# A change to a kernel

A Trainium2 kernel in raw Bass. Each change is traced through the code before it is run; then its result is given, and at the end why.

## The inputs

The reference program's inputs, by name, type and shape:

~~~text
L0_attn_x: float32 [4, 1024, 128]
L0_attn_Wqkv_w: float32 [384, 128]
L0_attn_Wqkv_b: float32 [384]
L0_attn_gn_w: float32 [128]
L0_attn_gn_b: float32 [128]
L0_attn_out_w: float32 [128, 128]
L0_attn_out_b: float32 [128]
L0_ffn_router_w: float32 [16, 128]
L0_ffn_bias: float32 [16]
L0_ffn_gate_w: float32 [16, 128, 128]
L0_ffn_up_w: float32 [16, 128, 128]
L0_ffn_down_w: float32 [16, 128, 128]
L0_ffn_sh_gate_w: float32 [128, 256]
L0_ffn_sh_up_w: float32 [128, 256]
L0_ffn_sh_down_w: float32 [256, 128]
~~~

## The kernel

This version passes the check below. Parts that the changes do not touch are left out, as marked.

~~~python
from contextlib import ExitStack
import concourse.bass as bass
from concourse import mybir
F32 = mybir.dt.float32
F32R = mybir.dt.float32r
U32 = mybir.dt.uint32
ALU = mybir.AluOpType
ACT = mybir.ActivationFunctionType
AX = mybir.AxisListType
P = 128
HEAD = 4
EPS = 1e-5
# ... lines 13 to 15 left out
SHARED = 2
BLOCK = 512
TILES = BLOCK // P
NEAR_ZERO = 2.0 ** -24
def macaron_kernel(nc, x, Wqkv_w, Wqkv_b, gn_w, gn_b, out_w, out_b, router_w, bias,
                   gate_w, up_w, down_w, sh_gate_w, sh_up_w, sh_down_w, out):
    BATCH, SEQ, D = x.shape
    E = router_w.shape[0]
    UNITS = SHARED + E
    PAIR = 2 * UNITS
    BT = SEQ // P
    NBLK = BATCH * SEQ // BLOCK
    STEPS = 2 * NBLK
# ... lines 29 to 39 stand in the diff
    ctx = ExitStack()
    with ctx:
        def sb(name, shape, dt=F32):
            return ctx.enter_context(nc.sbuf_tensor(name, shape, dt))
        def pb(name):
            return ctx.enter_context(nc.psum_tensor(name, [P, 512], F32))
        def sem(name):
            return ctx.enter_context(nc.semaphore(name))
        X = sb("X", [P, BATCH * BT, P])
        W_in = sb("W_in", [P, UNITS, 3, P])
        W_hi = sb("W_hi", [P, UNITS, 3, P], F32R)
        W_lo = sb("W_lo", [P, UNITS, 3, P], F32R)
# ... lines 52 to 68 stand in the diff
        sil = sb("sil", [P, TILES, E])
        rcl = sb("rcl", [P, TILES, E])
        score = sb("score", [P, TILES, E])
        sel = sb("sel", [P, TILES, E])
# ... lines 73 to 94 left out
        ident = sb("ident", [P, P])
        half = sb("half", [P, BT])
        before = sb("before", [P, TILES, GROUPS, GROUPS])
# ... lines 98 to 100 left out
        R_in = sb("R_in", [E, P])
        RT_hi = sb("RT_hi", [P, E], F32R)
        RT_lo = sb("RT_lo", [P, E], F32R)
        ebias = sb("ebias", [P, TILES, E])
        Wq = sb("Wq", [P, P + 1])
        Wk_in = sb("Wk_in", [P, P])
        Wv_in = sb("Wv_in", [P, P])
        Wo_in = sb("Wo_in", [P, P])
# ... lines 109 to 111 left out
        bk = sb("bk", [P, 1])
        bvb = sb("bvb", [P, P])
        bob = sb("bob", [P, P])
        gw = sb("gw", [P, 1])
# ... lines 116 to 124 stand in the diff
        s_row = sb("s_row", [P, P])
        nmu = sb("nmu", [P, 1])
        P1 = sb("P1", [P, P])
# ... lines 128 to 143 left out
        gms = sb("gms", [P, 1])
        gsh = sb("gsh", [P, 1])
# ... lines 146 to 150 left out
        gateP = [pb("gateP0"), pb("gateP1")]
        upP = [pb("upP0"), pb("upP1")]
        yP = pb("yP")
        prepP = pb("prepP")
        backP = pb("backP")
        attP = pb("attP")
# ... lines 157 to 168 stand in the diff
        xt_done, xt_hi_ready, xt_lo_ready = sem("xt_done"), sem("xt_hi_ready"), sem("xt_lo_ready")
        logits_done, silu_route, route_seq = sem("logits_done"), sem("silu_route"), sem("route_seq")
        norm_seq = sem("norm_seq")
        z_ready, row_added = sem("z_ready"), sem("row_added")
        ct_done, ct_ready, ct_stored = sem("ct_done"), sem("ct_ready"), sem("ct_stored")
        cb_in = [sem(f"cb_in{i}") for i in range(E // ESEM)]
        stored = sem("stored")
        att_seq = sem("att_seq")
# ... lines 177 to 189 stand in the diff
            sp.dma_start(W_in[:, 0:SHARED, 2, :],
                         sh_down_w.rearrange("(s f) d -> f s d", s=SHARED)).then_inc(w_in[0], 16)
            for g in range(E // ESEM):
                for i, w in enumerate((gate_w, up_w, down_w)):
                    sp.dma_start(W_in[:, SHARED + g * ESEM:SHARED + (g + 1) * ESEM, i, :],
                                 w[g * ESEM:(g + 1) * ESEM].rearrange("e k m -> k e m")
                                 ).then_inc(w_in[1 + g], 16)
                if g == 0:
                    sp.dma_start(X[:, TILES:BT, :], x_v[0][:, TILES:BT, :]).then_inc(x_rest, 16)
            for b in range(1, BATCH):
                sp.dma_start(X[:, b * BT:(b + 1) * BT, :], x_v[b]).then_inc(x_rest, 16)
            def spread_weights(t, first):
                sp.wait_ge(ct_ready, t + 1)
                sp.dma_start(combT[bass.ds(t, 1)].rearrange("o e n -> (o e) n"),
                             CT[:, :]).then_inc(ct_stored, 16)
# ... lines 205 to 211 stand in the diff
            def store(t):
                sp.wait_ge(x_updated, t + 1)
                blk = t - NBLK
                dst = out_v[bass.ds(blk // 2, 1), bass.ds(blk % 2, 1)]
                sp.dma_start(dst.rearrange("b h p j d -> (b h p) j d"),
                             X[:, bass.ds(blk * TILES, TILES), :]).then_inc(stored, 16)
            spread_weights(0, True)
            with sp.Fori(1, NBLK + 1) as t:
                spread_weights(t, False)
            with sp.Fori(NBLK + 1, STEPS) as t:
                spread_weights(t, False)
                store(t - 1)
            store(STEPS - 1)
# ... lines 225 to 249 stand in the diff
            pool.memset(Gc[:, :], 0.0).then_inc(const_seq, 1)
            pool.iota(enum[:, :, :, :], pattern=[[0, TILES], [1, E], [0, TOP_K]], base=0,
                      channel_multiplier=0, allow_small_or_imprecise_dtypes=True).then_inc(const_seq, 1)
            pool.wait_ge(const_seq, 9)
            pool.affine_select(out=before[:, :, :, :], in_=before[:, :, :, :], compare_op=ALU.is_ge,
                               fill=0.0, base=-1, pattern=[[0, TILES], [1, GROUPS], [-1, GROUPS]],
                               channel_multiplier=0).then_inc(const_seq, 1)
            heads = blk1[:, :].rearrange("p (h c) -> p h c", c=HEAD)
            pool.affine_select(out=heads, in_=heads, compare_op=ALU.is_ge, fill=0.0, base=0,
                               pattern=[[-HEAD, P // HEAD], [0, HEAD]],
                               channel_multiplier=1).then_inc(const_seq, 1)
            pool.wait_ge(const_seq, 11)
# ... lines 262 to 297 stand in the diff
            with pool.Fori(ATT0, ATT1) as p:
                pair(p, False, True, False)
            with pool.Fori(ATT1, LAST) as p:
                pair(p, False, False, False)
            pair(LAST, False, False, True)
        @block.tensor
        def _(pe):
            def product(dst, hi_w, lo_w, hi_x, lo_x, start, stop):
                pe.matmul(dst, hi_w, hi_x, start=start, stop=False)
                pe.matmul(dst, lo_w, hi_x, start=False, stop=False)
                return pe.matmul(dst, hi_w, lo_x, start=False, stop=stop)
            def down(n, u, t):
                w = u % UNITS
# ... lines 311 to 318 stand in the diff
                    mm = pe.transpose(backP[:, j * P:(j + 1) * P], YT[:, j * P:(j + 1) * P], ident[:, :])
                mm.then_inc(y_back, 1)
            def transpose_next(t):
                pe.wait_ge(xn_ready, t + 1)
                for j in range(TILES):
                    mm = pe.transpose(prepP[:, j * P:(j + 1) * P], XN[:, j, :], ident[:, :])
                mm.then_inc(xt_done, 1)
            def logits(t, q):
                pe.wait_ge(xt_lo_ready, t + 1)
                for j in range(TILES):
                    hi, lo = XT_hi[:, q, j * P:(j + 1) * P], XT_lo[:, q, j * P:(j + 1) * P]
                    mm = product(prepP[:, j * E:(j + 1) * E], hi, lo, RT_hi[:, :], RT_lo[:, :], True, True)
                mm.then_inc(logits_done, 1)
            def transpose_weights(t):
                pe.wait_ge(route_seq, ROUTE_OPS * (t + 1))
                for j in range(TILES):
                    mm = pe.transpose(prepP[0:E, j * P:(j + 1) * P], comb[:, j, :], ident[:, :])
                mm.then_inc(ct_done, 1)
            def attention_stage(u, b):
                v = ATT_OPS * b
# ... lines 339 to 345 stand in the diff
                        mm = pe.transpose(attP[:, j * P:(j + 1) * P], XA[:, g * TILES + j, 0:P], ident[:, :])
                    mm.then_inc(att_pe, 1)
                if u == 16:
                    pe.wait_ge(att_act, 6 * b + 2)
                    for j in range(BT):
                        mm = pe.matmul(attP[:, 0:P + 1], XA[:, j, 0:P], XA[:, j, :],
                                       start=(j == 0), stop=(j == BT - 1))
# ... lines 353 to 368 stand in the diff
                if u == 24:
# ... lines 370 to 391 stand in the diff
                        mm = pe.matmul(attP[:, j * P:(j + 1) * P], XAT[:, g * TILES + j, :], Bm[:, :],
                                       start=True, stop=True)
                    mm.then_inc(att_pe, 1)
            def pair(p, first, attention, last):
                n, t0 = PAIR * p, 2 * p
                for u in range(PAIR + (LAG if last else 0)):
                    w, s = u % UNITS, u // UNITS
                    if u < PAIR:
                        if first and u < UNITS:
# ... lines 401 to 415 stand in the diff
                        if w == 7:
                            logits(t0 + s + 1, (s + 1) % 2)
                        if w == 16:
# ... lines 419 to 433 stand in the diff
            with pe.Fori(ATT1, LAST) as p:
                pair(p, False, False, False)
            pair(LAST, False, False, True)
            transpose_back(STEPS - 1)
        @block.scalar
        def _(act):
            def split_high(unit):
                if unit == 0:
                    act.wait_ge(w_in[0], 48)
                if unit >= SHARED and (unit - SHARED) % ESEM == 0:
                    act.wait_ge(w_in[1 + (unit - SHARED) // ESEM], 48)
                act.copy(W_hi[:, unit, :, :], W_in[:, unit, :, :]).then_inc(w_hi_done, 1)
# ... lines 446 to 451 stand in the diff
            def route_silu(t):
                act.wait_ge(route_seq, ROUTE_OPS * t + 3)
                act.activation(sil[:, :, :], lg[:, :, :], ACT.Silu).then_inc(silu_route, 1)
            def copy_weights(t):
                act.wait_ge(ct_done, t + 1)
                if not (isinstance(t, int) and t == 0):
# ... lines 458 to 463 stand in the diff
                    act.copy(XAT[:, g * TILES:(g + 1) * TILES, :], attP[:, :]).then_inc(att_act, 1)
                if u == 17:
                    act.wait_ge(att_pe, 12 * b + 3)
                    act.copy(GS[:, :], attP[:, 0:P + 1]).then_inc(att_act, 1)
                if u == 23:
                    act.wait_ge(att_pe, 12 * b + 6)
                    act.copy(AT[:, :], attP[:, 0:P + 1]).then_inc(att_act, 1)
                    act.copy(Am[:, :], attP[:, 2 * P:3 * P]).then_inc(att_act, 1)
                if u == 30:
                    act.wait_ge(att_pe, 12 * b + 10)
                    act.copy(Bm[:, :], attP[:, 0:P]).then_inc(att_act, 1)
            def pair(p, first, attention, last):
                n, t0 = PAIR * p, 2 * p
                for u in range(PAIR + (LAG + 1 if last else 0)):
                    w, s = u % UNITS, u // UNITS
                    if w == LAG and not (first and s == 0):
                        copy_y(t0 + s - 1)
                    if u < PAIR:
                        act.wait_ge(gate_done, n + u + 1)
                        if not (first and u < 2):
                            act.wait_ge(mul_done, n + u - 1)
                        act.activation(S[:, u % 2, :], gateP[u % 2][:, :], ACT.Silu).then_inc(silu_done, 1)
                    if first and u + LAG < UNITS:
                        split_high(u + LAG)
                    if u <= PAIR and not (first and u == 0):
                        v = u - 1
# ... lines 490 to 500 stand in the diff
                            route_silu(t0 + s + 1)
                        if w == 17:
# ... lines 503 to 518 stand in the diff
            with act.Fori(ATT1, LAST) as p:
                pair(p, False, False, False)
# ... lines 521 to 533 stand in the diff
                dve.wait_ge(seq, base + 3)
                dve.tensor_tensor(var_out, tmp[:, 3, :], tmp[:, 4, :], ALU.add).then_inc(seq, 1)
            def stats(t, blk):
                for j in range(TILES):
# ... lines 538 to 551 stand in the diff
                                  ALU.subtract).then_inc(xt_lo_ready, 1)
            G16 = TILES * GROUPS
            def route(t, part):
                base = ROUTE_OPS * t
                sel4 = sel[:, :, :].rearrange("p t (g i) -> p (t g) i", i=PER_GROUP)
                if part == 0:
                    dve.wait_ge(logits_done, t + 1)
                    flat = prepP[:, 0:TILES * E]
# ... lines 560 to 618 left out
                if part == 5:
                    for j in range(TILES):
                        ins = dve.max(top8[:, j, :], masked[:, j, :])
                    ins.then_inc(route_seq, 1)
                if part == 6:
                    for j in range(TILES):
                        ins = dve.max_index(idx8[:, j, :], top8[:, j, :], masked[:, j, :])
# ... lines 626 to 646 left out
            def residual(t, blk):
                dve.wait_ge(y_back, t + 1)
                xb = X[:, bass.ds(blk * TILES, TILES), :].rearrange("p j d -> p (j d)")
                dve.scalar_tensor_tensor(xb, backP[:, :], 0.5, xb, ALU.mult,
                                         ALU.add).then_inc(x_updated, 1)
            def attention_stage(u, b):
                v = ATT_OPS * b
                if 6 < u <= 9 or u == 10:
# ... lines 655 to 657 left out
                    for j in (j0, j0 + 1):
                        ins = dve.bn_stats(ast[:, j, :], X[:, bass.ds(b * BT + j, 1), :]
# ... lines 660 to 675 stand in the diff
                                      ALU.mult).then_inc(att_seq, 1)
                    dve.tensor_scalar(Gc[:, P:P + 1], GS[:, P:P + 1], 1.0 / SEQ, None, ALU.mult)
                    dve.tensor_scalar(nmu[:, :], GS[:, P:P + 1], -1.0 / SEQ / SEQ, None, ALU.mult)
# ... lines 679 to 685 stand in the diff
                                             ALU.mult, ALU.add).then_inc(att_seq, 1)
                    dve.scalar_tensor_tensor(Gc[:, 0:P], attP[:, 2 * P:3 * P], nmu[:, :], Gn[:, :],
                                             ALU.mult, ALU.add).then_inc(att_seq, 1)
                if u == 21:
# ... lines 690 to 696 stand in the diff
                    dve.wait_ge(att_act, 6 * b + 5)
                    dve.tensor_tensor(quad[:, :], attP[:, 0:P], AT[:, 0:P], ALU.mult).then_inc(att_seq, 1)
# ... lines 699 to 711 stand in the diff
                    dve.wait_ge(att_pe, 12 * b + 9)
# ... lines 713 to 726 stand in the diff
                    dve.tensor_scalar(zb[:, :], ones[:, :], z1[:, :], None, ALU.mult).then_inc(att_seq, 1)
                if u == 30:
                    dve.wait_ge(att_pe, 12 * b + 10)
                    dve.wait_ge(att_act, 6 * b + 6)
                    dve.tensor_tensor(brow[:, :], attP[:, P:2 * P], bob[:, :], ALU.add).then_inc(att_seq, 1)
# ... lines 732 to 738 stand in the diff
                    g = (u - 32) // 2
                    xb = X[:, bass.ds(b * BT + g * TILES, TILES), :].rearrange("p j d -> p (j d)")
# ... lines 741 to 782 stand in the diff
                            route(t, w - 8)
                    if attention:
# ... lines 785 to 798 stand in the diff
                route(0, part)
            pair(0, True, False, False)
            with dve.Fori(ATT0, ATT1) as p:
                pair(p, False, True, False)
# ... lines 803 to 808 stand in the diff
        "L0_ffn_up_w", "L0_ffn_down_w", "L0_ffn_sh_gate_w", "L0_ffn_sh_up_w", "L0_ffn_sh_down_w"]
_OUTS = [((4, 1024, 128), "float32")]
# ... lines 811 to 828 left out
~~~

## The check

Each version is built for the chip and then run in the instruction-level simulator with its race detector on. The run must end, and the outputs must be finite and agree with the reference within bounds. A version can fail by a data race, a semaphore race, a deadlock, NaN or inf, wrong values, a read of memory that it has not written, or a refusal by the build. The simulator fills memory that was never written with NaN and refuses most reads of bytes that still belong to an earlier tile.

## Change 1, to the kernel above

~~~diff
--- before.py
+++ after.py
@@ -29,11 +29,15 @@
     PAIRS = STEPS // 2
     LAST = PAIRS - 1
     ATT0, ATT1 = 1, BATCH + 1
-    LAG = 3
+    LAG = 4
+    SUS = 3
+    SLOTS = 4
+    POOL_WEIGHTED = (9, 11, 13, 15)
     ESEM = 4
     ROUTE_OPS = 27
+    IDENT_AT = 4
     CONSTS = 12
-    ATT_OPS = 21
+    ATT_OPS = 20
     assert D == P and BT * P == SEQ and NBLK == 2 * BATCH and E == GROUPS * PER_GROUP
     x_v = x.rearrange("b (p j) d -> b p j d", j=BT)
     out_v = out.rearrange("b (p h j) d -> b h p j d", h=2, j=TILES)
@@ -52,17 +56,18 @@
         XT_hi = sb("XT_hi", [P, 2, BLOCK], F32R)
         XT_lo = sb("XT_lo", [P, 2, BLOCK], F32R)
         S = sb("S", [P, 2, BLOCK])
-        SU = sb("SU", [P, 2, BLOCK])
-        A = sb("A", [P, 3, BLOCK])
-        A_hi = sb("A_hi", [P, 3, BLOCK], F32R)
-        A_lo = sb("A_lo", [P, 3, BLOCK], F32R)
+        SU = sb("SU", [P, SUS, BLOCK])
+        A = sb("A", [P, SLOTS, BLOCK])
+        A_hi = sb("A_hi", [P, SLOTS, BLOCK], F32R)
+        A_lo = sb("A_lo", [P, SLOTS, BLOCK], F32R)
         CB = sb("CB", [P, E, BLOCK])
         YT = sb("YT", [P, BLOCK])
         bst = sb("bst", [P, TILES, 6])
         parts = sb("parts", [P, 5, TILES])
-        mean = sb("mean", [P, TILES])
+        nmean = sb("nmean", [P, TILES])
         vareps = sb("vareps", [P, TILES])
         rstd = sb("rstd", [P, TILES])
+        shift = sb("shift", [P, TILES])
         XN = sb("XN", [P, TILES, P])
         lg = sb("lg", [P, TILES, E])
         near = sb("near", [P, TILES, E])
@@ -116,9 +121,10 @@
         gb = sb("gb", [P, 1])
         ast = sb("ast", [P, BT, 6])
         aparts = sb("aparts", [P, 5, BT])
-        amean = sb("amean", [P, BT])
+        anmean = sb("anmean", [P, BT])
         avar = sb("avar", [P, BT])
         arstd = sb("arstd", [P, BT])
+        ashift = sb("ashift", [P, BT])
         XA = sb("XA", [P, BT, P + 1])
         XAT = sb("XAT", [P, BT, P])
         GS = sb("GS", [P, P + 1])
@@ -157,12 +163,13 @@
         combT = nc.dram_tensor("combT", [STEPS, E, BLOCK], F32, kind="Internal").ap()
         x_first, x_rest = sem("x_first"), sem("x_rest")
         w_in = [sem(f"w_in{i}") for i in range(1 + E // ESEM)]
-        small_in = sem("small_in")
+        router_in, small_in = sem("router_in"), sem("small_in")
         const_seq = sem("const_seq")
         w_hi_done, w_lo_done = sem("w_hi_done"), sem("w_lo_done")
         setup_psum, setup_sb = sem("setup_psum"), sem("setup_sb")
         gate_done, up_done, down_done = sem("gate_done"), sem("up_done"), sem("down_done")
-        silu_done, mul_done, weighted = sem("silu_done"), sem("mul_done"), sem("weighted")
+        silu_done, mul_done = sem("silu_done"), sem("mul_done")
+        weighted, pool_weighted = sem("weighted"), sem("pool_weighted")
         high_done, low_done = sem("high_done"), sem("low_done")
         y_copied, y_back, x_updated = sem("y_copied"), sem("y_back"), sem("x_updated")
         stats_seq, rstd_ready, xn_ready = sem("stats_seq"), sem("rstd_ready"), sem("xn_ready")
@@ -177,13 +184,21 @@
         att_pow = sem("att_pow")
         att_pe = sem("att_pe")
         att_act = sem("att_act")
+        xa_ready = sem("xa_ready")
         attended = sem("attended")
         block = ctx.enter_context(nc.Block())
-        def mod(p, m):
-            return p % m
+        VE = E - len(POOL_WEIGHTED)
+        POOLED = len(POOL_WEIGHTED)
+        def weighted_by(step, w):
+            if w in POOL_WEIGHTED:
+                return pool_weighted, POOLED * step + POOL_WEIGHTED.index(w) + 1
+            return weighted, VE * step + sum(v not in POOL_WEIGHTED for v in range(SHARED, w + 1))
         @block.sync
         def _(sp):
             sp.dma_start(X[:, 0:TILES, :], x_v[0][:, 0:TILES, :]).then_inc(x_first, 16)
+            sp.dma_start(R_in[:, :], router_w).then_inc(router_in, 16)
+            sp.dma_start(ebias[:, :, :], bias.unsqueeze(0).unsqueeze(0).broadcast_to([P, TILES, E])
+                         ).then_inc(router_in, 16)
             for i, w in enumerate((sh_gate_w, sh_up_w)):
                 sp.dma_start(W_in[:, 0:SHARED, i, :],
                              w.rearrange("d (s f) -> d s f", s=SHARED)).then_inc(w_in[0], 16)
@@ -205,7 +220,7 @@
                 sp.wait_ge(ct_stored, 16 * (t + 1))
                 for g in range(E // ESEM):
                     if not first:
-                        sp.wait_ge(weighted, E * (t - 1) + (g + 1) * ESEM)
+                        sp.wait_ge(high_done, UNITS * (t - 1) + SHARED + (g + 1) * ESEM)
                     src = combT[bass.ds(t, 1), g * ESEM:(g + 1) * ESEM, :]
                     sp.dma_start(CB[:, g * ESEM:(g + 1) * ESEM, :],
                                  src.broadcast_to([P, ESEM, BLOCK])).then_inc(cb_in[g], 16)
@@ -225,25 +240,24 @@
             sp.wait_ge(stored, 16 * NBLK)
         @block.gpsimd
         def _(pool):
-            for dst, src in ((R_in[:, :], router_w),
-                             (Wq[:, 0:P], Wqkv_w[0:P]),
-                             (Wq[:, P:P + 1], Wqkv_b[0:P].unsqueeze(1)),
-                             (Wk_in[:, :], Wqkv_w[P:2 * P]),
-                             (Wv_in[:, :], Wqkv_w[2 * P:3 * P]),
-                             (Wo_in[:, :], out_w),
-                             (bk[:, :], Wqkv_b[P:2 * P].unsqueeze(1)),
-                             (gw[:, :], gn_w.unsqueeze(1)),
-                             (gb[:, :], gn_b.unsqueeze(1)),
-                             (bvb[:, :], Wqkv_b[2 * P:3 * P].unsqueeze(0).broadcast_to([P, P])),
-                             (bob[:, :], out_b.unsqueeze(0).broadcast_to([P, P])),
-                             (ebias[:, :, :], bias.unsqueeze(0).unsqueeze(0).broadcast_to([P, TILES, E]))):
-                pool.dma_start(dst, src).then_inc(small_in, 16)
+            def split_low(unit):
+                pool.wait_ge(w_hi_done, unit + 1)
+                pool.tensor_tensor(W_lo[:, unit, :, :], W_in[:, unit, :, :],
+                                   W_hi[:, unit, :, :].bitcast(F32),
+                                   ALU.subtract).then_inc(w_lo_done, 1)
+            def step_rstd(t):
+                pool.wait_ge(stats_seq, 4 * (t + 1))
+                pool.tensor_tensor(rstd[:, :], vareps[:, :], half[:, 0:TILES],
+                                   ALU.pow).then_inc(rstd_ready, 1)
+                pool.wait_ge(rstd_ready, 2 * t + 1)
+                pool.tensor_tensor(shift[:, :], nmean[:, :], rstd[:, :], ALU.mult).then_inc(rstd_ready, 1)
             pool.memset(ident[:, :], 0.0).then_inc(const_seq, 1)
             pool.memset(half[:, :], -0.5).then_inc(const_seq, 1)
             pool.memset(ones[:, :], 1.0).then_inc(const_seq, 1)
             pool.wait_ge(const_seq, 1)
             pool.affine_select(out=ident[:, :], in_=ident[:, :], compare_op=ALU.not_equal, fill=1.0,
                                base=0, pattern=[[-1, P]], channel_multiplier=1).then_inc(const_seq, 1)
+            step_rstd(0)
             pool.memset(before[:, :, :, :], 1.0).then_inc(const_seq, 1)
             pool.memset(XA[:, :, :], 1.0).then_inc(const_seq, 1)
             pool.memset(blk1[:, :], 1.0).then_inc(const_seq, 1)
@@ -262,36 +276,34 @@
             pool.affine_select(out=heads, in_=heads, compare_op=ALU.is_ge, fill=0.0, base=HEAD - 1,
                                pattern=[[HEAD, P // HEAD], [0, HEAD]],
                                channel_multiplier=-1).then_inc(const_seq, 1)
-            def split_low(unit):
-                pool.wait_ge(w_hi_done, unit + 1)
-                pool.tensor_tensor(W_lo[:, unit, :, :], W_in[:, unit, :, :],
-                                   W_hi[:, unit, :, :].bitcast(F32),
-                                   ALU.subtract).then_inc(w_lo_done, 1)
-            def step_rstd(t):
-                pool.wait_ge(stats_seq, 4 * (t + 1))
-                pool.tensor_tensor(rstd[:, :], vareps[:, :], half[:, 0:TILES],
-                                   ALU.pow).then_inc(rstd_ready, 1)
             def pair(p, first, attention, last):
                 n = PAIR * p
                 for u in range(PAIR):
                     w, s = u % UNITS, u // UNITS
                     if first and u + LAG < UNITS:
                         split_low(u + LAG)
+                    if w in POOL_WEIGHTED:
+                        pool.wait_ge(mul_done, n + u + 1)
+                        pool.wait_ge(cb_in[(w - SHARED) // ESEM], 16 * (2 * p + s + 1))
+                        pool.tensor_tensor(A[:, u % SLOTS, :], SU[:, u % SUS, :], CB[:, w - SHARED, :],
+                                           ALU.mult).then_inc(pool_weighted, 1)
                     if w == 1 and not (last and s == 1):
                         step_rstd(2 * p + s + 1)
                     if attention and u == 10:
                         pool.wait_ge(att_seq, ATT_OPS * (p - ATT0) + 4)
                         pool.tensor_tensor(arstd[:, :], avar[:, :], half[:, :],
                                            ALU.pow).then_inc(att_pow, 1)
+                        pool.wait_ge(att_pow, 3 * (p - ATT0) + 1)
+                        pool.tensor_tensor(ashift[:, :], anmean[:, :], arstd[:, :],
+                                           ALU.mult).then_inc(att_pow, 1)
                     if attention and u == 28:
-                        pool.wait_ge(att_seq, ATT_OPS * (p - ATT0) + 16)
+                        pool.wait_ge(att_seq, ATT_OPS * (p - ATT0) + 15)
                         pool.tensor_tensor(grstd[:, :], gvar[:, :], half[:, 0:1],
                                            ALU.pow).then_inc(att_pow, 1)
                     pool.wait_ge(high_done, n + u + 1)
-                    pool.tensor_tensor(A_lo[:, u % 3, :], A[:, u % 3, :],
-                                       A_hi[:, u % 3, :].bitcast(F32),
+                    pool.tensor_tensor(A_lo[:, u % SLOTS, :], A[:, u % SLOTS, :],
+                                       A_hi[:, u % SLOTS, :].bitcast(F32),
                                        ALU.subtract).then_inc(low_done, 1)
-            step_rstd(0)
             for unit in range(LAG):
                 split_low(unit)
             pair(0, True, False, False)
@@ -311,8 +323,8 @@
                 if w == 0 and not (isinstance(t, int) and t == 0):
                     pe.wait_ge(y_copied, t)
                 pe.wait_ge(low_done, n + u + 1)
-                product(yP[:, :], W_hi[:, w, 2, :], W_lo[:, w, 2, :], A_hi[:, u % 3, :],
-                        A_lo[:, u % 3, :], w == 0, w == UNITS - 1).then_inc(down_done, 1)
+                product(yP[:, :], W_hi[:, w, 2, :], W_lo[:, w, 2, :], A_hi[:, u % SLOTS, :],
+                        A_lo[:, u % SLOTS, :], w == 0, w == UNITS - 1).then_inc(down_done, 1)
             def transpose_back(t):
                 pe.wait_ge(y_copied, t + 1)
                 for j in range(TILES):
@@ -339,7 +351,7 @@
                 if u in (12, 14):
                     g = (u - 12) // 2
                     if g == 0:
-                        pe.wait_ge(att_seq, v + 5)
+                        pe.wait_ge(xa_ready, b + 1)
                     else:
                         pe.wait_ge(att_act, 6 * b + 1)
                     for j in range(TILES):
@@ -353,16 +365,16 @@
                     mm.then_inc(att_pe, 1)
                 if u == 18:
                     pe.wait_ge(att_act, 6 * b + 3)
-                    pe.wait_ge(att_seq, v + 6)
+                    pe.wait_ge(att_seq, v + 5)
                     pe.matmul(attP[:, 0:P], GS[:, 0:P], WvT[:, :], start=True, stop=True)
                     pe.matmul(attP[:, P:2 * P], s_row[:, :], WvT[:, :], start=True, stop=True)
                     pe.matmul(attP[:, 2 * P:3 * P], s_row[:, :], ident[:, :],
                               start=True, stop=True).then_inc(att_pe, 1)
                 if u == 20:
-                    pe.wait_ge(att_seq, v + 9)
+                    pe.wait_ge(att_seq, v + 8)
                     pe.matmul(attP[:, 0:P], WkT[:, :], P1[:, :], start=True, stop=True).then_inc(att_pe, 1)
                 if u == 22:
-                    pe.wait_ge(att_seq, v + 11)
+                    pe.wait_ge(att_seq, v + 10)
                     pe.matmul(attP[:, 0:P + 1], Mm[:, :], Wq[:, :], start=True, stop=True)
                     pe.matmul(attP[:, 2 * P:3 * P], Wq[:, 0:P], Mm[:, :],
                               start=True, stop=True).then_inc(att_pe, 1)
@@ -370,22 +382,22 @@
                     pe.wait_ge(att_act, 6 * b + 5)
                     pe.matmul(attP[:, 0:P + 1], Am[:, :], Gc[:, :], start=True, stop=True).then_inc(att_pe, 1)
                 if u == 26:
-                    pe.wait_ge(att_seq, v + 13)
+                    pe.wait_ge(att_seq, v + 12)
                     pe.matmul(attP[:, 2 * P:2 * P + 1], blkm[:, :], chmean[:, :],
                               start=True, stop=True).then_inc(att_pe, 1)
                 if u == 27:
-                    pe.wait_ge(att_seq, v + 15)
+                    pe.wait_ge(att_seq, v + 14)
                     pe.matmul(attP[:, 3 * P:3 * P + 1], blkm[:, :], dev2[:, :],
                               start=True, stop=True).then_inc(att_pe, 1)
                 if u == 29:
-                    pe.wait_ge(att_seq, v + 20)
+                    pe.wait_ge(att_seq, v + 19)
                     pe.matmul(attP[:, 0:P], ATs[:, :], WoT[:, :], start=True, stop=True)
                     pe.matmul(attP[:, P:2 * P], zb[:, :], WoT[:, :], start=True, stop=True).then_inc(att_pe, 1)
                 if u in (31, 33):
                     g = (u - 31) // 2
                     if g == 0:
                         pe.wait_ge(att_act, 6 * b + 6)
-                        pe.wait_ge(att_seq, v + 21)
+                        pe.wait_ge(att_seq, v + 20)
                     else:
                         pe.wait_ge(attended, 2 * b + 1)
                     for j in range(TILES):
@@ -401,15 +413,18 @@
                             pe.wait_ge(w_lo_done, u + 1)
                         if w == 0:
                             pe.wait_ge(xt_lo_ready, t0 + s + 1)
-                        if not (first and u < 2):
-                            pe.wait_ge(mul_done, n + u - 1)
-                        for i, (dst, done) in enumerate(((gateP[u % 2], gate_done), (upP[u % 2], up_done))):
+                        for i, (dst, done, left) in enumerate(((gateP[u % 2], gate_done, silu_done),
+                                                               (upP[u % 2], up_done, mul_done))):
+                            if not (first and u < 2):
+                                pe.wait_ge(left, n + u - 1)
                             product(dst[:, :], W_hi[:, w, i, :], W_lo[:, w, i, :], XT_hi[:, s, :],
                                     XT_lo[:, s, :], True, True).then_inc(done, 1)
                     if not (first and u < LAG):
                         down(n, u - LAG, t0 + (u - LAG) // UNITS)
                     if w == 5 and not (first and s == 0):
                         transpose_back(t0 + s - 1)
+                    if first and u == 3:
+                        transpose_weights(0)
                     if not (last and s >= 1):
                         if w == 4:
                             transpose_next(t0 + s + 1)
@@ -419,15 +434,16 @@
                             transpose_weights(t0 + s + 1)
                     if attention:
                         attention_stage(u, p - ATT0)
-            pe.wait_ge(const_seq, CONSTS)
+            pe.wait_ge(const_seq, IDENT_AT)
+            pe.wait_ge(router_in, 32)
+            pe.transpose(attP[:, 3 * P:3 * P + E], R_in[:, :], ident[0:E, 0:E]).then_inc(setup_psum, 1)
             transpose_next(0)
-            pe.wait_ge(small_in, 16 * 12)
+            pe.wait_ge(setup_sb, 2)
+            logits(0, 0)
+            pe.wait_ge(small_in, 16 * 10)
             for i, w in enumerate((Wk_in, Wv_in, Wo_in)):
-                pe.transpose(attP[:, i * P:(i + 1) * P], w[:, :], ident[:, :])
-            pe.transpose(attP[:, 3 * P:3 * P + E], R_in[:, :], ident[0:E, 0:E]).then_inc(setup_psum, 1)
-            pe.wait_ge(setup_sb, 5)
-            logits(0, 0)
-            transpose_weights(0)
+                mm = pe.transpose(attP[:, i * P:(i + 1) * P], w[:, :], ident[:, :])
+            mm.then_inc(setup_psum, 1)
             pair(0, True, False, False)
             with pe.Fori(ATT0, ATT1) as p:
                 pair(p, False, True, False)
@@ -446,6 +462,13 @@
             def copy_y(t):
                 act.wait_ge(down_done, UNITS * (t + 1))
                 act.copy(YT[:, :], yP[:, :]).then_inc(y_copied, 1)
+            def normalise(t, blk):
+                act.wait_ge(rstd_ready, 2 * (t + 1))
+                for j in range(TILES):
+                    ins = act.activation(XN[:, j, :], X[:, bass.ds(blk * TILES + j, 1), :]
+                                         .rearrange("p o d -> p (o d)"), ACT.Identity,
+                                         scale=rstd[:, j:j + 1], bias=shift[:, j:j + 1])
+                ins.then_inc(xn_ready, 1)
             def next_high(t, q):
                 act.wait_ge(xt_done, t + 1)
                 act.copy(XT_hi[:, q, :], prepP[:, :]).then_inc(xt_hi_ready, 1)
@@ -458,6 +481,15 @@
                     act.wait_ge(ct_stored, 16 * t)
                 act.copy(CT[:, :], prepP[0:E, :]).then_inc(ct_ready, 1)
             def attention_stage(u, b):
+                if u in (11, 12):
+                    if u == 11:
+                        act.wait_ge(att_pow, 3 * b + 2)
+                    for j in range(TILES * (u - 11), TILES * (u - 10)):
+                        ins = act.activation(XA[:, j, 0:P], X[:, bass.ds(b * BT + j, 1), :]
+                                             .rearrange("p o d -> p (o d)"), ACT.Identity,
+                                             scale=arstd[:, j:j + 1], bias=ashift[:, j:j + 1])
+                    if u == 12:
+                        ins.then_inc(xa_ready, 1)
                 if u in (13, 15):
                     g = (u - 13) // 2
                     act.wait_ge(att_pe, 12 * b + 1 + g)
@@ -490,11 +522,15 @@
                         if v % UNITS < SHARED:
                             act.wait_ge(mul_done, n + v + 1)
                         else:
-                            act.wait_ge(weighted, E * t0 + v // UNITS * E + v % UNITS - SHARED + 1)
-                        if not (first and v < 3):
-                            act.wait_ge(down_done, n + v - 2)
-                        act.copy(A_hi[:, v % 3, :], A[:, v % 3, :]).then_inc(high_done, 1)
+                            act.wait_ge(*weighted_by(t0 + v // UNITS, v % UNITS))
+                        if not (first and v < SLOTS):
+                            act.wait_ge(down_done, n + v + 1 - SLOTS)
+                        act.copy(A_hi[:, v % SLOTS, :], A[:, v % SLOTS, :]).then_inc(high_done, 1)
+                    if first and u == 4:
+                        copy_weights(0)
                     if not (last and s >= 1):
+                        if w == 2:
+                            normalise(t0 + s + 1, 2 * ((p + s) % BATCH) + (1 - s))
                         if w == 5:
                             next_high(t0 + s + 1, (s + 1) % 2)
                         if w == 9:
@@ -503,16 +539,30 @@
                             copy_weights(t0 + s + 1)
                     if attention:
                         attention_stage(u, p - ATT0)
+            for dst, src in ((Wq[:, 0:P], Wqkv_w[0:P]),
+                             (Wq[:, P:P + 1], Wqkv_b[0:P].unsqueeze(1)),
+                             (Wk_in[:, :], Wqkv_w[P:2 * P]),
+                             (Wv_in[:, :], Wqkv_w[2 * P:3 * P]),
+                             (Wo_in[:, :], out_w),
+                             (bk[:, :], Wqkv_b[P:2 * P].unsqueeze(1)),
+                             (gw[:, :], gn_w.unsqueeze(1)),
+                             (gb[:, :], gn_b.unsqueeze(1)),
+                             (bvb[:, :], Wqkv_b[2 * P:3 * P].unsqueeze(0).broadcast_to([P, P])),
+                             (bob[:, :], out_b.unsqueeze(0).broadcast_to([P, P]))):
+                act.dma_start(dst, src).then_inc(small_in, 16)
+            normalise(0, 0)
             next_high(0, 0)
             act.wait_ge(setup_psum, 1)
+            act.copy(RT_hi[:, :], attP[:, 3 * P:3 * P + E]).then_inc(setup_sb, 1)
+            for unit in range(SHARED):
+                split_high(unit)
+            act.wait_ge(setup_psum, 2)
             act.copy(WkT[:, :], attP[:, 0:P]).then_inc(setup_sb, 1)
             act.copy(WvT[:, :], attP[:, P:2 * P]).then_inc(setup_sb, 1)
             act.copy(WoT[:, :], attP[:, 2 * P:3 * P]).then_inc(setup_sb, 1)
-            act.copy(RT_hi[:, :], attP[:, 3 * P:3 * P + E]).then_inc(setup_sb, 1)
-            for unit in range(LAG):
+            route_silu(0)
+            for unit in range(SHARED, LAG):
                 split_high(unit)
-            route_silu(0)
-            copy_weights(0)
             pair(0, True, False, False)
             with act.Fori(ATT0, ATT1) as p:
                 pair(p, False, True, False)
@@ -521,13 +571,13 @@
             pair(LAST, False, False, True)
         @block.vector
         def _(dve):
-            def merge_stats(seq, base, halves, mean_out, var_out, tmp):
+            def merge_stats(seq, base, halves, nmean_out, var_out, tmp):
                 dve.wait_ge(seq, base + 1)
                 dve.tensor_tensor(tmp[:, 0, :], halves[:, :, 1], halves[:, :, 4], ALU.add)
                 dve.tensor_tensor(tmp[:, 1, :], halves[:, :, 1], halves[:, :, 4], ALU.subtract)
                 dve.tensor_tensor(tmp[:, 2, :], halves[:, :, 2], halves[:, :, 5], ALU.add).then_inc(seq, 1)
                 dve.wait_ge(seq, base + 2)
-                dve.tensor_scalar(mean_out, tmp[:, 0, :], 0.5, None, ALU.mult)
+                dve.tensor_scalar(nmean_out, tmp[:, 0, :], -0.5, None, ALU.mult)
                 dve.scalar_tensor_tensor(tmp[:, 3, :], tmp[:, 1, :], 0.25, tmp[:, 1, :], ALU.mult, ALU.mult)
                 dve.tensor_scalar(tmp[:, 4, :], tmp[:, 2, :], 1.0 / P, EPS, ALU.mult,
                                   ALU.add).then_inc(seq, 1)
@@ -538,14 +588,7 @@
                     ins = dve.bn_stats(bst[:, j, :], X[:, bass.ds(blk * TILES + j, 1), :]
                                        .rearrange("p o d -> p (o d)"))
                 ins.then_inc(stats_seq, 1)
-                merge_stats(stats_seq, 4 * t, bst, mean[:, :], vareps[:, :], parts)
-            def normalise(t, blk):
-                dve.wait_ge(rstd_ready, t + 1)
-                for j in range(TILES):
-                    ins = dve.tensor_scalar(XN[:, j, :], X[:, bass.ds(blk * TILES + j, 1), :]
-                                            .rearrange("p o d -> p (o d)"),
-                                            mean[:, j:j + 1], rstd[:, j:j + 1], ALU.subtract, ALU.mult)
-                ins.then_inc(xn_ready, 1)
+                merge_stats(stats_seq, 4 * t, bst, nmean[:, :], vareps[:, :], parts)
             def next_low(t, q):
                 dve.wait_ge(xt_hi_ready, t + 1)
                 dve.tensor_tensor(XT_lo[:, q, :], prepP[:, :], XT_hi[:, q, :].bitcast(F32),
@@ -660,16 +703,7 @@
                                            .rearrange("p o d -> p (o d)"))
                     if u == 10:
                         ins.then_inc(att_seq, 1)
-                        merge_stats(att_seq, v, ast, amean[:, :], avar[:, :], aparts)
-                if u in (11, 12):
-                    if u == 11:
-                        dve.wait_ge(att_pow, 2 * b + 1)
-                    for j in range(TILES * (u - 11), TILES * (u - 10)):
-                        ins = dve.tensor_scalar(XA[:, j, 0:P], X[:, bass.ds(b * BT + j, 1), :]
-                                                .rearrange("p o d -> p (o d)"),
-                                                amean[:, j:j + 1], arstd[:, j:j + 1], ALU.subtract, ALU.mult)
-                    if u == 12:
-                        ins.then_inc(att_seq, 1)
+                        merge_stats(att_seq, v, ast, anmean[:, :], avar[:, :], aparts)
                 if u == 17:
                     dve.wait_ge(att_act, 6 * b + 3)
                     dve.tensor_scalar(s_row[:, :], ones[:, :], GS[:, P:P + 1], None,
@@ -679,7 +713,7 @@
                     dve.tensor_scalar(Gn[:, :], GS[:, 0:P], 1.0 / SEQ, None, ALU.mult).then_inc(att_seq, 1)
                 if u == 19:
                     dve.wait_ge(att_pe, 12 * b + 4)
-                    dve.wait_ge(att_seq, v + 7)
+                    dve.wait_ge(att_seq, v + 6)
                     dve.scalar_tensor_tensor(P1[:, :], bvb[:, :], GS[:, P:P + 1], attP[:, 0:P],
                                              ALU.mult, ALU.add)
                     dve.scalar_tensor_tensor(rv[:, :], bvb[:, :], float(SEQ), attP[:, P:2 * P],
@@ -690,7 +724,7 @@
                     dve.wait_ge(att_pe, 12 * b + 5)
                     dve.scalar_tensor_tensor(Mf[:, :], rv[:, :], bk[:, :], attP[:, 0:P],
                                              ALU.mult, ALU.add).then_inc(att_seq, 1)
-                    dve.wait_ge(att_seq, v + 10)
+                    dve.wait_ge(att_seq, v + 9)
                     dve.tensor_tensor(Mm[:, :], Mf[:, :], blk1[:, :], ALU.mult).then_inc(att_seq, 1)
                 if u == 25:
                     dve.wait_ge(att_pe, 12 * b + 7)
@@ -699,13 +733,13 @@
                     dve.tensor_tensor(chmean[:, :], attP[:, P:P + 1], AT[:, P:P + 1],
                                       ALU.add).then_inc(att_seq, 1)
                 if u == 26:
-                    dve.wait_ge(att_seq, v + 13)
+                    dve.wait_ge(att_seq, v + 12)
                     dve.tensor_reduce(chvar[:, :], quad[:, :], AX.X, ALU.add)
                     dve.wait_ge(att_pe, 12 * b + 8)
                     dve.tensor_copy(gmean[:, :], attP[:, 2 * P:2 * P + 1])
                     dve.tensor_tensor(dev[:, :], chmean[:, :], attP[:, 2 * P:2 * P + 1],
                                       ALU.subtract).then_inc(att_seq, 1)
-                    dve.wait_ge(att_seq, v + 14)
+                    dve.wait_ge(att_seq, v + 13)
                     dve.scalar_tensor_tensor(dev2[:, :], dev[:, :], dev[:, :], chvar[:, :],
                                              ALU.mult, ALU.add).then_inc(att_seq, 1)
                 if u == 27:
@@ -713,14 +747,14 @@
                     dve.tensor_scalar(gvar[:, :], attP[:, 3 * P:3 * P + 1], EPS, None,
                                       ALU.add).then_inc(att_seq, 1)
                 if u == 28:
-                    dve.wait_ge(att_pow, 2 * b + 2)
+                    dve.wait_ge(att_pow, 3 * b + 3)
                     dve.tensor_tensor(gsc1[:, :], grstd[:, :], gw[:, :], ALU.mult).then_inc(att_seq, 1)
-                    dve.wait_ge(att_seq, v + 17)
+                    dve.wait_ge(att_seq, v + 16)
                     dve.tensor_tensor(gms[:, :], gmean[:, :], gsc1[:, :], ALU.mult)
                     dve.tensor_scalar(ATs[:, :], AT[:, 0:P], gsc1[:, :], None, ALU.mult).then_inc(att_seq, 1)
+                    dve.wait_ge(att_seq, v + 17)
+                    dve.tensor_tensor(gsh[:, :], gb[:, :], gms[:, :], ALU.subtract).then_inc(att_seq, 1)
                     dve.wait_ge(att_seq, v + 18)
-                    dve.tensor_tensor(gsh[:, :], gb[:, :], gms[:, :], ALU.subtract).then_inc(att_seq, 1)
-                    dve.wait_ge(att_seq, v + 19)
                     dve.scalar_tensor_tensor(z1[:, :], AT[:, P:P + 1], gsc1[:, :], gsh[:, :],
                                              ALU.mult, ALU.add).then_inc(z_ready, 1)
                     dve.wait_ge(z_ready, b + 1)
@@ -732,7 +766,7 @@
                 if u in (31, 33):
                     g = (u - 31) // 2
                     xb = X[:, bass.ds(b * BT + g * TILES, TILES), :]
-                    dve.wait_ge(att_seq, v + 21)
+                    dve.wait_ge(att_seq, v + 20)
                     dve.tensor_tensor(xb, xb, brow[:, :].unsqueeze(1).broadcast_to([P, TILES, P]),
                                       ALU.add).then_inc(row_added, 1)
                 if u in (32, 34):
@@ -741,42 +775,47 @@
                     dve.wait_ge(att_pe, 12 * b + 11 + g)
                     dve.wait_ge(row_added, 2 * b + 1 + g)
                     dve.tensor_tensor(xb, attP[:, :], xb, ALU.add).then_inc(attended, 1)
+            def weight(p, u, first):
+                n, w, s = PAIR * p, u % UNITS, u // UNITS
+                if w < SHARED or w in POOL_WEIGHTED:
+                    return
+                e = w - SHARED
+                dve.wait_ge(mul_done, n + u + 1)
+                if e % ESEM == 0 or w - 1 in POOL_WEIGHTED:
+                    dve.wait_ge(cb_in[e // ESEM], 16 * (2 * p + s + 1))
+                if not (first and u < SLOTS):
+                    dve.wait_ge(low_done, n + u + 1 - SLOTS)
+                dve.tensor_tensor(A[:, u % SLOTS, :], SU[:, u % SUS, :], CB[:, e, :],
+                                  ALU.mult).then_inc(weighted, 1)
             def pair(p, first, attention, last):
                 n, t0 = PAIR * p, 2 * p
                 for u in range(PAIR):
                     w, s = u % UNITS, u // UNITS
                     if w in (13, 14) and not (last and s == 1):
                         dve.wait_ge(route_seq, ROUTE_OPS * (t0 + s + 1) + (21 if w == 13 else 22))
+                    if not (first and u == 0):
+                        weight(p, u - 1, first)
                     dve.wait_ge(silu_done, n + u + 1)
                     dve.wait_ge(up_done, n + u + 1)
                     if w < SHARED:
-                        if not (first and u < 3):
-                            dve.wait_ge(low_done, n + u - 2)
-                        dve.tensor_tensor(A[:, u % 3, :], upP[u % 2][:, :], S[:, u % 2, :],
-                                          ALU.mult).then_inc(mul_done, 1)
+                        if not (first and u < SLOTS):
+                            dve.wait_ge(low_done, n + u + 1 - SLOTS)
+                        dst = A[:, u % SLOTS, :]
                     else:
-                        e = w - SHARED
-                        dve.tensor_tensor(SU[:, u % 2, :], upP[u % 2][:, :], S[:, u % 2, :],
-                                          ALU.mult).then_inc(mul_done, 1)
-                        dve.wait_ge(mul_done, n + u + 1)
-                        if e % ESEM == 0:
-                            dve.wait_ge(cb_in[e // ESEM], 16 * (t0 + s + 1))
-                        if not (first and u < 3):
-                            dve.wait_ge(low_done, n + u - 2)
-                        dve.tensor_tensor(A[:, u % 3, :], SU[:, u % 2, :], CB[:, e, :],
-                                          ALU.mult).then_inc(weighted, 1)
+                        if (w - SUS) in POOL_WEIGHTED:
+                            dve.wait_ge(*weighted_by(t0 + s, w - SUS))
+                        dst = SU[:, u % SUS, :]
+                    dve.tensor_tensor(dst, upP[u % 2][:, :], S[:, u % 2, :], ALU.mult).then_inc(mul_done, 1)
                     if w == 6 and not (first and s == 0):
-                        residual(t0 + s - 1, 2 * mod(p - 1 + s, BATCH) + (1 - s))
+                        residual(t0 + s - 1, 2 * ((p - 1 + s) % BATCH) + (1 - s))
                     if not (last and s == 1):
-                        t, blk = t0 + s + 1, 2 * mod(p + s, BATCH) + (1 - s)
+                        t, blk = t0 + s + 1, 2 * ((p + s) % BATCH) + (1 - s)
                         if w == 0:
                             if first and s == 0:
                                 dve.wait_ge(x_rest, 16 * BATCH)
                             if not first:
                                 dve.wait_ge(mul_done, n)
                             stats(t, blk)
-                        if w == 2:
-                            normalise(t, blk)
                         if w == 5:
                             next_low(t, (s + 1) % 2)
                         if 8 <= w < 16:
@@ -785,14 +824,13 @@
                         attention_stage(u, p - ATT0)
             dve.wait_ge(x_first, 16)
             stats(0, 0)
-            normalise(0, 0)
+            dve.wait_ge(setup_sb, 1)
+            dve.tensor_tensor(RT_lo[:, :], attP[:, 3 * P:3 * P + E], RT_hi[:, :].bitcast(F32),
+                              ALU.subtract).then_inc(setup_sb, 1)
             next_low(0, 0)
+            dve.wait_ge(router_in, 32)
             dve.wait_ge(const_seq, CONSTS)
             dve.tensor_scalar(blkm[:, :], blk1[:, :], 1.0 / HEAD, None, ALU.mult)
-            dve.wait_ge(setup_sb, 4)
-            dve.tensor_tensor(RT_lo[:, :], attP[:, 3 * P:3 * P + E], RT_hi[:, :].bitcast(F32),
-                              ALU.subtract).then_inc(setup_sb, 1)
-            dve.wait_ge(small_in, 16 * 12)
             for part in range(8):
                 if part in (5, 6):
                     dve.wait_ge(route_seq, 21 if part == 5 else 22)
@@ -803,6 +841,7 @@
             with dve.Fori(ATT1, LAST) as p:
                 pair(p, False, False, False)
             pair(LAST, False, False, True)
+            weight(LAST, PAIR - 1, False)
             residual(STEPS - 1, NBLK - 1)
 _INS = ["L0_attn_x", "L0_attn_Wqkv_w", "L0_attn_Wqkv_b", "L0_attn_gn_w", "L0_attn_gn_b",
         "L0_attn_out_w", "L0_attn_out_b", "L0_ffn_router_w", "L0_ffn_bias", "L0_ffn_gate_w",
~~~

### Trace

1. Hunks, in order.
- Constants: LAG 3→4, SUS 3, SLOTS 4, POOL_WEIGHTED, IDENT_AT 4, ATT_OPS 21→20.
- SBUF: SU 3 slots; A, A_hi, A_lo 4 slots; nmean, shift, anmean, ashift.
- Semaphores: router_in, pool_weighted, xa_ready added; weighted_by gives a semaphore and a count.
- SP: router and bias loads moved here; the CB refill waits on high_done.
- Pool: step_rstd also makes shift, and step_rstd(0) moves up; Pool weights w = 9, 11, 13, 15; att_pow is 3 per batch.
- PE: ring modulo, att_seq counts one lower, gate and up waits split, transpose_weights(0) moved into pair 0 at u == 3, setup reordered.
- ACT: normalise and the XA writes arrive from DVE; high copies wait on weighted_by; copy_weights(0) moved into pair 0 at u == 4; small DMAs moved here.
- DVE: normalise and XA removed, weighting delayed by one unit, setup reordered.

2. Rings. The passing code's w == 16 and w == 17 stages and the group loads fit E = 16, so UNITS = 18, PAIR = 36. 36 % 4 = 0 and 36 % 3 = 0, so slots agree across pairs. A write of A by DVE at u = 4 waits low_done 1, which is unit 0's. A_hi at v = 4 waits down_done 1. A Pool write at u = 9 follows Pool's own wait of high_done 9 for unit 8, so unit 5's high copy of slot 1 is done. No slot is reused early.

3. SU under Pool. Pool reads unit 9's SU[0] after mul_done 10. DVE at w = 12 waits weighted_by(t, 9) before writing SU[0]. Unit 15's slot is next written at w = 3 of the next step (u = 21); is it covered? At u = 19, w = 1, DVE waits low_done n + 16, which includes unit 15, and Pool's multiply precedes that. This closes it.

4. CB. DVE waits cb_in at w = 2, 6, 10, 12, 14, 16; Pool waits at each of its units. The refill waits `high_done, UNITS * (t - 1) + SHARED + (g + 1) * ESEM`. ACT's high copies each wait for their weighting, so all readers of group g are done.

5. Statistics. Pool writes rstd(1) at u = 1 after high_done 1, which ACT raises after normalise(0, 0). DVE rewrites nmean only after next_low, whose xt_hi_ready follows xn_ready and rstd_ready 2. The AP scalars [P, 1] are legal for ACT's scale and bias, since the Trainium skill (ScalarE: Activation LUTs) allows per-partition pointer operands for both.

6. half. step_rstd(0) reads half, memset as const increment 2, while Pool has waited only const_seq 1. Formerly waits for 9 and 11 stood before it. The Trainium skill (GPSIMD Engine Reference) names a hazard when a different core wrote the partitions; here both instructions split the partitions identically. A detector asking for a completion wait could still object. This remains a possible data race, not a certain one.

7. Setup order. PE raises setup_psum 1; ACT copies RT_hi, setup_sb 1; DVE makes RT_lo, setup_sb 2; PE waits 2, then logits, then the weight transposes and setup_psum 2. ACT's WkT increments follow setup_psum 2, so they cannot satisfy PE's wait for 2. DVE's routing of step 0 runs before its pair 0; ACT's route_silu(0) precedes ACT's pair 0. Setup ends.

8. Pair 0, ACT, by hand. u = 0: silu 0. u = 1: silu 1, then v = 0 waits mul_done 1, high copy. u = 2: silu 2, v = 1 waits mul_done 2, high copy, normalise(1). u = 3: waits gate_done 4 and mul_done 2, silu 3, then v = 2. Since 2 is not below SHARED, it waits `weighted_by(0, 2)`: weighted ≥ VE * 0 + 1 = 1.

9. Who raises weighted to 1? DVE `weight(0, 2, True)`, called at DVE u = 3. It waits mul_done 3, available from DVE u = 2. Then e = 0, so it waits `cb_in[0]` ≥ 16. Only SP's spread_weights raises cb_in, and spread_weights(0, True) begins with `sp.wait_ge(ct_ready, t + 1)`, that is ct_ready ≥ 1. The preload of CB has no other source.

10. Who raises ct_ready to 1? ACT copy_weights(0), now under `if first and u == 4`. Its old call before `pair(0, True, False, False)` is removed. ACT is held at u = 3 by step 8, and a queue does not pass its own wait. The loop is: ACT u = 3 waits for weighted 1; DVE waits for cb_in[0] 16; SP waits for ct_ready 1; ct_ready waits for ACT u = 4.

11. Can anything else break the loop? Pool's first weighting is w = 9 and raises pool_weighted, not weighted. Pool at u = 2 waits high_done 3, which ACT owes. PE at u = 3 does transpose_weights(0), since route_seq 27 and silu_done 2 are met, so ct_done rises but nobody reads it. PE at u = 4 has silu_done 3 and mul_done 3, runs down(0), then at u = 5 its up product waits mul_done 4, which DVE cannot give. Every queue stops.

12. A second fault at the same place: PE's transpose_next(1) at u = 4 writes prepP waiting only for xn_ready 2, raised at ACT u = 2. Nothing orders it after copy_weights(0)'s read of prepP at ACT u = 4. That read is never reached because of step 10.

13. Attention counts. Dropping DVE's XA increment shifts later waits by one: GS stage 5, Gn 6, P1 stage 8, Mm 10, chmean 12, dev2 14, gvar 15, zb 19, brow 20, equal to ATT_OPS. att_pow 3b + 2 for ashift and 3b + 3 for grstd match. xa_ready b + 1 carries through att_pow and att_seq the earlier DVE reads of attP.

14. Weighing. The cycle of steps 8 to 10 holds on every schedule, in the first pair. The half read of step 6 occurs earlier but is only possibly objectionable. The prepP overlap lies behind the stop. The forecast is a deadlock with ACT at u = 3 of pair 0.

Verdict before the run: it deadlocks (chance of passing: 3 in 100).

### Result

The version failed with a data race.

~~~text
RaceCondition: Single-core race (core 0)
READ(half) without proper synchronization with prior op WRITE(half) which is Pool instruction #6, but this READ is only synchronized with Pool instructions through #5.
Prior Instruction I-211 :  PL Memset out=[dt.float32@half_set:[[8, 128], [1, 8]]] mode=Const constant=3204448256  update:S[const_seq]++1
Current Instruction I-218 :  PL TensorTensor wait:S[stats_seq]>=4 out=[dt.float32@rstd_set:[[4, 128], [1, 4]]] in=[dt.float32@vareps_set:[[4, 128], [1, 4]], dt.float32@half_set:[[8, 128], [1, 4]]] op=AluOpType.pow  update:S[rstd_ready]++1
~~~

## Trying a fix

Step 6 found this fault: `step_rstd(0)` is I-218, and I-211, Pool instruction #6, is the `half` memset behind `const_seq` 2. The preceding wait must count 2. Steps 8 to 10 and 12 need `copy_weights(0)` earlier on ACT, before `normalise` for step 1.

~~~diff
--- before.py
+++ after.py
@@ -255,5 +255,5 @@
             pool.memset(half[:, :], -0.5).then_inc(const_seq, 1)
             pool.memset(ones[:, :], 1.0).then_inc(const_seq, 1)
-            pool.wait_ge(const_seq, 1)
+            pool.wait_ge(const_seq, 2)
             pool.affine_select(out=ident[:, :], in_=ident[:, :], compare_op=ALU.not_equal, fill=1.0,
                                base=0, pattern=[[-1, P]], channel_multiplier=1).then_inc(const_seq, 1)
@@ -527,5 +527,5 @@
                             act.wait_ge(down_done, n + v + 1 - SLOTS)
                         act.copy(A_hi[:, v % SLOTS, :], A[:, v % SLOTS, :]).then_inc(high_done, 1)
-                    if first and u == 4:
+                    if first and u == 2:
                         copy_weights(0)
                     if not (last and s >= 1):
~~~

Count 2 covers the `half` memset. ACT's copy at u = 2 waits for PE's u = 3, which needs only `silu_done` 2, `mul_done` 2 and `w_lo_done` 4, all reachable, so `cb_in[0]` no longer waits for ACT's u = 3. `xn_ready` 2 now follows the `prepP` read and orders `transpose_next(1)`. The remaining risk is a hazard in the moved attention or setup work that neither fault let the run reach. Chance of passing: 80 in 100.

The patched version failed with a data race.

~~~text
RaceCondition: Single-core race (core 0)
WRITE(A) without proper synchronization with prior op READ(A) which is Pool instruction #37, but this WRITE is only synchronized with Pool instructions through #36.
Prior Instruction I-266 :  PL TensorTensor wait:S[high_done]>=6 out=[dt.float32r@A_lo_set+512:[[2048, 128], [1, 512]]] in=[dt.float32@A_set+512:[[2048, 128], [1, 512]], dt.float32@A_hi_set+512:[[2048, 128], [1, 512]]] op=AluOpType.subtract  update:S[low_done]++1
Current Instruction I-283 :  PL TensorTensor wait:S[cb_in1]>=16 out=[dt.float32@A_set+512:[[2048, 128], [1, 512]]] in=[dt.float32@SU_set:[[1536, 128], [1, 512]], dt.float32@CB_set+3584:[[8192, 128], [1, 512]]] op=AluOpType.mult  update:S[pool_weighted]++1
~~~

### A second try, on top of the first

The `half` race of the first try is gone; the patch let the run pass the first pair's stopped loop, and another fault it hid now shows. The prior read I-266, Pool instruction #37, waits `high_done` ≥ 6, so it is unit 5's `A_lo` subtract on slot 1. I-283 is the Pool weighting of unit 9, whose slot is 9 % 4 = 1. Before it Pool waited `high_done` 9, `mul_done` 10 and `cb_in1` 16, which cover Pool only through #36. Queue order is no completion wait, and step 2 checked ACT's copy but not Pool's own read of the slot. DVE's `weight` has the missing wait, `low_done, n + u + 1 - SLOTS`. Pool needs the same count for all four weighted units, so one line in the shared branch mends them.

~~~diff
--- before.py
+++ after.py
@@ -286,4 +286,5 @@
                         pool.wait_ge(mul_done, n + u + 1)
                         pool.wait_ge(cb_in[(w - SHARED) // ESEM], 16 * (2 * p + s + 1))
+                        pool.wait_ge(low_done, n + u + 1 - SLOTS)
                         pool.tensor_tensor(A[:, u % SLOTS, :], SU[:, u % SUS, :], CB[:, w - SHARED, :],
                                            ALU.mult).then_inc(pool_weighted, 1)
~~~

At unit 9 the wait is for `low_done` 6, raised by I-266 itself, which stands earlier in Pool's queue; the count can always be met, so no deadlock follows. In later pairs n + u - 3 again names the slot's last user. Pool's rewrites of `rstd` and `A_lo` are already ordered through ACT or PE. A hazard first reached in the attention pairs remains possible, but the printed counts there agree. Chance of passing: 82 in 100.

The patched version passed the check.

The run confirms the three edits together; none was tested alone, and the patched version was not run on a chip. The patch cures both races and keeps the change. The first edit also holds `ident`'s affine_select for `half`'s memset, and ACT's `normalise` for step 1 now stands behind PE's u = 3. The first try's "needs only" is false: `transpose_weights(0)` also waits for `route_seq` 27. Most of the routing that raises it stands in left-out lines, so that this count is reached rests on the runs. No printed place still needs mending.

## Why change 1 failed

The rule comes from both messages: a Pool access that conflicts with an earlier Pool access needs a wait that proves the earlier one complete, directly or through another engine, or an explicit drain between them, and queue order does not count. It holds for a read after a write and for a write after a read. Before the change `step_rstd(0)` stood after Pool's waits for `const_seq` 9 and 11. Pool did not write `A`; DVE did, behind `low_done, n + u - 2`.

On a chip this pair is likely harmless (not run). Both instructions span 128 partitions, so each Q7 core reads what it wrote itself. The GPSIMD Engine Reference gives the stale-read hazard for partitions that a different core wrote, and has a core start the next instruction once its share is finished.

The trace in hindsight. Step 6 had the right pair, the right wait and the former waits, but closed with "a possible data race, not a certain one". Step 14 then ranked it below a stop in pair 0, though it is reached in setup. It left open whether equal partition splits would satisfy the detector. The code argues otherwise: Pool waits on its own semaphore between `ident`'s memset and its affine_select, and `pool.wait_ge(rstd_ready, 2 * t + 1)` separates two instructions with the same split.

The deadlock of steps 8 to 11 survives a recount, but no run showed it, because the first race came before it. With `copy_weights(0)` at ACT's u == 2 the runs got past that place. PE's `transpose_weights(0)` could stay at u == 3, and the `prepP` read now precedes `normalise` on ACT, so step 12's overlap goes too.

Step 2 is false where it says "No slot is reused early". It checked ACT's copy but not Pool's own subtraction, which also reads the slot. At u = 9 Pool's waits imply only `low_done` 5 and unit 5 needs 6, which the patched version waits for.

To carry over. When a Pool instruction is added, or moved ahead of waits on Pool's own semaphore, count what the remaining waits prove for each operand it reads and for the earlier readers of what it writes. Treat an unproved conflict between two Pool instructions as a certain race for this checker, even where the Q7 partition split suggests the chip would be safe.
